# A change to a kernel

A Trainium2 kernel in Tile for eight cores. Each change is traced through the code before it is run; then its result is given, and at the end why.

## The inputs

From the reference program:

~~~python
kernel_name = 'mk_adj_resnorm_d2_adj_r2_981c21'
_drawn_inputs = setup_float32
def setup_float32(seed: int=0):
    np.random.seed(seed)
    _w = jnp.asarray
    def _rec_inputs():
        import jax
        import jax.numpy as jnp
        _gk = jax.random.key(0)
        x = -0.0002928 + 1 * jax.random.normal(jax.random.fold_in(_gk, 1), (4096, 256), jnp.float32)
        _a = jax.random.bernoulli(jax.random.fold_in(_gk, 2), 0.00195312, (4096, 4096))
        _a = jnp.logical_or(_a, jnp.eye(4096, dtype=bool))
        _af = _a.astype(jnp.float32)
        _af = _af * jax.random.uniform(jax.random.fold_in(_gk, 3), (4096, 4096), jnp.float32, 0.05, 1)
        adj = _af
        return (x, adj)
    x, adj = _rec_inputs()
    def _L0_gnn_setup():
        import jax, jax.numpy as jnp
        import numpy as np
        N_NODES = 4096
        DIM = 256
        key = jax.random.key(0)
        k1, k2, k3, k4 = jax.random.split(key, 4)
        x = jax.random.normal(k1, (N_NODES, DIM), dtype=jnp.float32)
        adj = jax.random.uniform(k2, (N_NODES, N_NODES), dtype=jnp.float32)
        bound = 1.0 / np.sqrt(DIM)
        W = jax.random.uniform(k3, (DIM, DIM), minval=-bound, maxval=bound, dtype=jnp.float32)
        b = jax.random.uniform(k4, (DIM,), minval=-bound, maxval=bound, dtype=jnp.float32)
        return {'x': x, 'adj': adj, 'W': W, 'b': b}
    _L0_gnn_all = _L0_gnn_setup()
    _L0_gnn_in = {k: v for k, v in _L0_gnn_all.items() if k in ('W', 'b')}
    del _L0_gnn_all
    def _L1_gnn_setup():
        import jax, jax.numpy as jnp
        import numpy as np
        N = 4096
        D = 256
        key = jax.random.key(0)
        ks = jax.random.split(key, 6)
        s = 1.0 / np.sqrt(D)
        return {'x': jax.random.normal(ks[0], (N, D), jnp.float32), 'spatial_encoding': jax.random.normal(ks[1], (N, N), jnp.float32), 'edge_encoding': jax.random.normal(ks[2], (N, N), jnp.float32), 'Wq': jax.random.normal(ks[3], (D, D), jnp.float32) * s, 'bq': jnp.zeros((D,), jnp.float32), 'Wk': jax.random.normal(ks[4], (D, D), jnp.float32) * s, 'bk': jnp.zeros((D,), jnp.float32), 'Wv': jax.random.normal(ks[5], (D, D), jnp.float32) * s, 'bv': jnp.zeros((D,), jnp.float32)}
    _L1_gnn_all = _L1_gnn_setup()
    _L1_gnn_in = {k: v for k, v in _L1_gnn_all.items() if k in ('Wq', 'bq', 'Wk', 'bk', 'Wv', 'bv')}
    del _L1_gnn_all
    return {'x': x, 'adj': adj, 'L0_gnn_W': _L0_gnn_in['W'], 'L0_gnn_b': _L0_gnn_in['b'], 'L1_gnn_Wq': _L1_gnn_in['Wq'], 'L1_gnn_bq': _L1_gnn_in['bq'], 'L1_gnn_Wk': _L1_gnn_in['Wk'], 'L1_gnn_bk': _L1_gnn_in['bk'], 'L1_gnn_Wv': _L1_gnn_in['Wv'], 'L1_gnn_bv': _L1_gnn_in['bv']}
def setup_float32(seed=0):
    import zlib
    import numpy as np
    out = dict(_drawn_inputs(seed))
    spreads = {'L1_gnn_bq': (0.0, 0.8), 'L1_gnn_bk': (0.0, 0.8), 'L1_gnn_bv': (0.0, 0.1)}
    factors = {}
    for name, (base, spread) in spreads.items():
        noise = np.random.default_rng([zlib.crc32(name.encode()), seed]).standard_normal(out[name].shape)
        drawn = base * np.exp(spread * noise) if base else spread * noise
        out[name] = jnp.asarray(drawn.astype(out[name].dtype))
    for name, factor in factors.items():
        out[name] = (out[name] * factor).astype(out[name].dtype)
    return out
def setup_inputs():
    return {k: jnp.asarray(v).astype(jnp.bfloat16) for k, v in setup_float32(0).items()}
~~~

## The kernel

This version passes the check below.

~~~python
from concourse import bass, mybir
from concourse.masks import make_identity
BF = mybir.dt.bfloat16
F32 = mybir.dt.float32
ACT = mybir.ActivationFunctionType
ALU = mybir.AluOpType
ET = mybir.EngineType
P = 128
N = 4096
D = 256
NC = 16
NB = 4
R = 8
GW = 2 * P + D + 2
ZLO = 1e-25
ZHI = 1e30
ALL_GOOD = 0x45800000
def input_shard_spec():
    return {}
def exact_max_pass(tc, cst, G, xs, ident, adj, out, big, accp, fp):
    nc = tc.nc
    xv = xs[:].rearrange("p c e d -> p (c e d)").rearrange("p (c n) -> p c n", c=2)
    xw = xv.rearrange("p c (a r h i e) -> p c h e a r i", a=4, r=R, h=2, i=32, e=2)
    for b in range(NB):
        for c in range(2):
            nc.vector.tensor_copy(
                xw[:, c, b // 2, b % 2],
                G[b][:, :, c * P:(c + 1) * P].rearrange("p r (a i) -> p a r i", a=4))
    with tc.For_i(0, N, P) as n:
        an = fp.tile([P, N], BF, name="f_an")
        nc.sync.dma_start(out=an[:], in_=adj[bass.ds(n, P), :])
        xt = fp.tile([P, 2, P], BF, name="f_xt")
        nc.vector.tensor_copy(xt[:], xv[:, :, bass.ds(n, P)])
        pq = big.tile([P, 2, P], F32, name="bg")
        for cd in range(2):
            for c in range(2):
                nc.tensor.matmul(pq[:, cd, :], cst["M"][:, c, cd * P:(cd + 1) * P], xt[:, c, :],
                                 start=(c == 0), stop=(c == 1))
        q = fp.tile([P, 2, P], BF, name="f_q")
        for cd in range(2):
            nc.scalar.activation(q[:, cd, :], pq[:, cd, :], ACT.Identity, bias=cst["cq"][:, cd:cd + 1])
        anv = an[:].rearrange("p (a r h i e) -> p r h e a i", a=4, r=R, h=2, i=32, e=2)
        sc = fp.tile([P, NB, R, P], F32, name="f_sc")
        for kb in range(NB):
            for r4 in range(0, R, 4):
                ps = big.tile([P, 4, P], F32, name="bg")
                for c in range(2):
                    nc.tensor.matmul(ps[:], q[:, c, :], G[kb][:, r4:r4 + 4, c * P:(c + 1) * P],
                                     start=(c == 0), stop=(c == 1))
                for k in range(4):
                    nc.vector.tensor_tensor(
                        sc[:, kb, r4 + k, :].rearrange("p (a i) -> p a i", a=4),
                        ps[:, k, :].rearrange("p (a i) -> p a i", a=4),
                        anv[:, r4 + k, kb // 2, kb % 2], ALU.add)
        m = fp.tile([P, 1], F32, name="f_m")
        nc.vector.tensor_reduce(m[:], sc[:].rearrange("p b r i -> p (b r i)"), mybir.AxisListType.X, ALU.max)
        nc.vector.tensor_scalar(m[:], m[:], -2.0, None, ALU.mult)
        pr = an[:].rearrange("p (t i) -> p t i", i=P)
        nc.scalar.activation(pr, sc[:].rearrange("p b r i -> p (b r) i"), ACT.Exp, scale=2.0, bias=m[:])
        av = accp.tile([P, D + 1], F32, name="acc")
        for kb in range(NB):
            for r4 in range(0, R, 4):
                pp = big.tile([P, 4, P], BF, name="bg")
                for k in range(4):
                    nc.tensor.transpose(pp[:, k, :], pr[:, kb * R + r4 + k, :], ident[:])
                pt = fp.tile([P, 4, P], BF, name="f_pt")
                nc.vector.tensor_copy(pt[:], pp[:])
                for k in range(4):
                    nc.tensor.matmul(av[:], pt[:, k, :], G[kb][:, r4 + k, D:2 * D + 1],
                                     start=(kb == 0 and r4 == 0 and k == 0),
                                     stop=(kb == NB - 1 and r4 == 4 and k == 3))
        px = big.tile([P, D], BF, name="bg")
        for c in range(2):
            nc.tensor.transpose(px[:, c * P:(c + 1) * P], xt[:, c, :], ident[:])
        h = fp.tile([P, D], F32, name="f_h")
        nc.vector.tensor_tensor(h[:], px[:], cst["bvb"][:], ALU.add)
        rz = fp.tile([P, 1], F32, name="f_rz")
        nc.vector.reciprocal(rz[:], av[:, D:D + 1])
        nc.vector.scalar_tensor_tensor(h[:], av[:, 0:D], rz[:], h[:], ALU.mult, ALU.add)
        st = fp.tile([P, 6], F32, name="f_st")
        nc.vector.bn_stats(st[:], h[:])
        mv = fp.tile([P, 2], F32, name="f_mv")
        nc.vector.bn_aggr(mv[:], st[:])
        rs = fp.tile([P, 1], F32, name="f_rs")
        nc.vector.tensor_scalar(rs[:], mv[:, 1:2], 1e-5, None, ALU.add)
        nc.gpsimd.tensor_tensor(rs[:], rs[:], cst["mhalf"][:], ALU.pow)
        o = fp.tile([P, D], BF, name="f_o")
        nc.vector.tensor_scalar(o[:], h[:], mv[:, 0:1], rs[:], ALU.subtract, ALU.mult)
        nc.sync.dma_start(out=out[bass.ds(n, P), :], in_=o[:])
def kernel(tc, ins, outs):
    nc = tc.nc
    x, adj = ins["x"], ins["adj"]
    out = outs[0]
    pid = nc.vector.partition_id()
    with (
        tc.sbuf_pool(name="const", bufs=1) as cp,
        tc.sbuf_pool(name="work", bufs=4) as wp,
        tc.sbuf_pool(name="pt", bufs=5) as ptp,
        tc.sbuf_pool(name="fb", bufs=1) as fp,
        tc.psum_pool(name="big", bufs=4) as big,
        tc.psum_pool(name="acc", bufs=4) as accp,
    ):
        G = [cp.tile([P, R, GW], BF, name=f"G{b}") for b in range(NB)]
        O = [cp.tile([P, R, D + 2], BF, name=f"O{b}") for b in range(NB)]
        cst = {}
        with tc.collective(
            replica_groups=[list(range(8))],
            shared_outs=[g[:] for g in G] + [o[:] for o in O],
            sems=2 * NB,
        ) as cc, tc.manual_schedule(engines={ET.PE, ET.DVE, ET.Activation, ET.SP, ET.Pool}):
            xs = cp.tile([P, NC, 2, D], BF, name="xs")
            xr = x.rearrange("(a c p e) d -> a p c (e d)", a=4, c=NC, p=32, e=2)
            adr = adj.rearrange("(ai r h p e) (aj n) -> r h aj p e ai n", ai=4, r=R, h=2, p=32, e=2, aj=4)
            adr = adr[bass.ds(nc.sync.partition_id(), 1)]
            wl = {}
            ann = {}
            def load_adj(h, lo, n):
                t = cp.tile([P, 2, 4, n], BF, name=f"adjn{h}_{lo}")
                for a in range(4):
                    nc.sync.dma_start(out=t[32 * a:32 * a + 32],
                                      in_=adr[:, h, a, :, :, :, lo:lo + n].rearrange("o p e a n -> p (o e) a n"))
                ann[h, lo] = t
            def load_x(q, lo, hi):
                s = slice(lo, hi)
                for a in range(4):
                    q.dma_start(out=xs[32 * a:32 * a + 32, s].rearrange("p c e d -> p c (e d)"),
                                in_=xr[a][:, s])
            def load_w(k):
                t = cp.tile([P, 2, D], BF, name=k + "_n")
                nc.sync.dma_start(out=t[:], in_=ins[k].rearrange("(c p) d -> p c d", p=P))
                wl[k] = t
            load_x(nc.scalar, 0, 4)
            load_adj(0, 0, 256)
            ident = cp.tile([P, P], BF, name="ident")
            make_identity(nc, ident[:])
            for k in range(4, 16, 4):
                load_adj(0, 64 * k, 256)
                load_x(nc.gpsimd, k, k + 4)
            load_w("L0_gnn_W")
            load_adj(1, 0, 512)
            load_w("L1_gnn_Wv")
            load_w("L1_gnn_Wq")
            load_w("L1_gnn_Wk")
            load_adj(1, 512, 512)
            b0 = cp.tile([1, D], BF, name="b0")
            nc.gpsimd.dma_start(out=b0[:], in_=ins["L0_gnn_b"].rearrange("(o d) -> o d", o=1))
            bv = cp.tile([1, D], BF, name="bv")
            nc.gpsimd.dma_start(out=bv[:], in_=ins["L1_gnn_bv"].rearrange("(o d) -> o d", o=1))
            bq = cp.tile([P, 2], BF, name="bq")
            nc.gpsimd.dma_start(out=bq[:], in_=ins["L1_gnn_bq"].rearrange("(c p) -> p c", p=P))
            warm = cp.tile([P, 512], BF, name="warm")
            nc.vector.memset(warm[:], 0.0)
            pw = big.tile([P, 512], F32, name="bg")
            for _ in range(14):
                nc.tensor.matmul(pw[:], warm[:, 0:P], warm[:], start=True, stop=True)
            onesc = cp.tile([P, 1], BF, name="onesc")
            nc.gpsimd.memset(onesc[:], 1.0)
            ones1 = cp.tile([1, P], BF, name="ones1")
            nc.gpsimd.memset(ones1[:], 1.0)
            mhalf = cp.tile([P, 1], F32, name="mhalf")
            nc.gpsimd.memset(mhalf[:], -0.5)
            cst["mhalf"] = mhalf
            wu = cp.tile([P, 1], F32, name="wu")
            nc.scalar.activation(wu[:], mhalf[:], ACT.Exp)
            def transpose_w(name):
                w = wl[name]
                t = cp.tile([P, 2, D], BF, name=name + "_t")
                ps = big.tile([P, 2, D], BF, name="bg")
                for cd in range(2):
                    for cr in range(2):
                        nc.tensor.transpose(ps[:, cd, cr * P:(cr + 1) * P], w[:, cr, cd * P:(cd + 1) * P], ident[:])
                nc.scalar.copy(t[:], ps[:])
                return t
            AT = cp.tile([P, NC, NB, P, 2], BF, name="AT")
            AT32 = AT[:].rearrange("p c b i e -> p c b (i e)").bitcast(F32)
            qT = cp.tile([P, 2, NB, P], BF, name="qT")
            x1b = cp.tile([P, NB, D], F32, name="x1b")
            x1s = {}
            def prep_w():
                cst["wt"] = transpose_w("L0_gnn_W")
            def prep_wv():
                cst["wvt"] = transpose_w("L1_gnn_Wv")
            def prep_m():
                wq, wk = wl["L1_gnn_Wq"], wl["L1_gnn_Wk"]
                M = cp.tile([P, 2, D], BF, name="M")
                ps = big.tile([P, 2, D], F32, name="bg")
                for cd in range(2):
                    for ce in range(2):
                        nc.tensor.matmul(ps[:, cd, :], wq[:, ce, cd * P:(cd + 1) * P], wk[:, ce, :],
                                         start=(ce == 0), stop=(ce == 1))
                nc.scalar.activation(M[:], ps[:], ACT.Copy, scale=1.0 / 32.0)
                cst["M"] = M
            def prep_c():
                wk = wl["L1_gnn_Wk"]
                cq = cp.tile([P, 2], F32, name="cq")
                ps = big.tile([P, 2], F32, name="bg")
                for cd in range(2):
                    for ce in range(2):
                        nc.tensor.matmul(ps[:, cd:cd + 1], wk[:, ce, cd * P:(cd + 1) * P], bq[:, ce:ce + 1],
                                         start=(ce == 0), stop=(ce == 1))
                nc.scalar.activation(cq[:], ps[:], ACT.Copy, scale=1.0 / 32.0)
                cst["cq"] = cq
            def prep_bv():
                bvb = cp.tile([P, D], F32, name="bvb")
                ps = big.tile([P, D], F32, name="bg")
                nc.tensor.matmul(ps[:], ones1[:], bv[:], start=True, stop=True)
                nc.scalar.copy(bvb[:], ps[:])
                cst["bvb"] = bvb
            def layernorm_stats(h):
                n = h.shape[1]
                mv = wp.tile([P, n, 2], F32, name="mv")
                rs = wp.tile([P, n], F32, name="rs")
                for k in range(n):
                    st = wp.tile([P, 6], F32, name="st")
                    nc.vector.bn_stats(st[:], h[:, k])
                    nc.vector.bn_aggr(mv[:, k], st[:])
                nc.vector.tensor_scalar(rs[:], mv[:, :, 1], 1e-5, None, ALU.add)
                nc.gpsimd.tensor_tensor(rs[:], rs[:], mhalf[:].to_broadcast([P, n]), ALU.pow)
                return mv, rs
            def layernorm_apply(h, mv, rs, dst, k=0):
                nc.vector.tensor_scalar(dst, h, mv[:, k, 0:1], rs[:, k:k + 1], ALU.subtract, ALU.mult)
            def T(h, lo, n):
                for e in range(2):
                    for a in range(0, 4, 512 // n):
                        s = slice(a, a + 512 // n)
                        nc.vector.transpose(
                            out=AT32[:, lo // 64:(lo + n) // 64, 2 * h + e, :].rearrange(
                                "p c (a j) -> p a c j", a=4)[:, s],
                            in_=ann[h, lo][:, e, s, :].bitcast(F32).rearrange("p a (c j) -> p a c j", j=32))
            agg = {}
            def A(h, lo, hi):
                if lo == 0:
                    agg[h] = [accp.tile([P, 2, P], F32, name="acc") for _ in range(2)]
                for c in range(lo, hi):
                    for e in range(2):
                        for d in range(2):
                            nc.tensor.matmul(agg[h][d][:], xs[:, c, e, d * P:(d + 1) * P],
                                             AT[:, c, 2 * h:2 * h + 2, :, e],
                                             start=(c == 0 and e == 0), stop=(c == NC - 1 and e == 1))
            def chain(h):
                st = {}
                def s1():
                    at = wp.tile([P, 2, 2, P], BF, name="aggt")
                    nc.scalar.copy(at[:, 0], agg[h][0][:])
                    nc.vector.tensor_copy(at[:, 1], agg[h][1][:])
                    st["at"] = at
                def s2():
                    po = big.tile([P, 2, D], F32, name="bg")
                    for e in range(2):
                        nc.tensor.matmul(po[:, e], ones1[:], b0[:], start=True, stop=False)
                        for c in range(2):
                            nc.tensor.matmul(po[:, e], st["at"][:, c, e], cst["wt"][:, c, :],
                                             start=False, stop=(c == 1))
                    hh = wp.tile([P, 2, D], F32, name="h")
                    nc.vector.scalar_tensor_tensor(
                        hh[:].rearrange("p e d -> p (e d)"), po[:].rearrange("p e d -> p (e d)"), 0.0,
                        xs[:, bass.ds(pid * 2 + h, 1)].rearrange("p o e d -> p (o e d)"), ALU.max, ALU.add)
                    st["h"] = hh
                    st["mv"], st["rs"] = layernorm_stats(hh)
                def s3():
                    x1 = cp.tile([P, 2, D], BF, name=f"x1_{h}")
                    for e in range(2):
                        layernorm_apply(st["h"][:, e], st["mv"], st["rs"], x1[:, e], e)
                    st["x1"] = x1
                    x1s[h] = x1
                def s4():
                    send = cp.tile([P, 2, GW], BF, name=f"send{h}")
                    nc.gpsimd.memset(send[:, :, 2 * D:], 1.0)
                    px = big.tile([P, 2, D], BF, name="bg")
                    for e in range(2):
                        for c in range(2):
                            nc.tensor.transpose(px[:, e, c * P:(c + 1) * P], st["x1"][:, e, c * P:(c + 1) * P],
                                                ident[:])
                    nc.scalar.copy(send[:, :, 0:D], px[:])
                    st["send"] = send
                def s5():
                    send = st["send"]
                    pv = big.tile([P, 2, D], F32, name="bg")
                    for e in range(2):
                        for c in range(2):
                            nc.tensor.matmul(pv[:, e, :], send[:, e, c * P:(c + 1) * P], cst["wvt"][:, c, :],
                                             start=(c == 0), stop=(c == 1))
                    for e in range(2):
                        b = 2 * h + e
                        nc.scalar.copy(send[:, e, D:2 * D], pv[:, e, :])
                        cc.remote_dma_broadcast_einops(G[b][:], send[:, e], remote_sem=cc.sems[b],
                                                       repeat="R p f -> S p R f")
                        cc.wait_inc(cc.sems[b], 16, acquire=[G[b][:]])
                    pq = big.tile([P, 2, 2, P], F32, name="bg")
                    for cd in range(2):
                        for c in range(2):
                            nc.tensor.matmul(pq[:, cd], cst["M"][:, c, cd * P:(cd + 1) * P],
                                             send[:, :, c * P:(c + 1) * P], start=(c == 0), stop=(c == 1))
                    for cd in range(2):
                        nc.scalar.activation(qT[:, cd, 2 * h:2 * h + 2, :], pq[:, cd], ACT.Identity,
                                             bias=cst["cq"][:, cd:cd + 1])
                return [s1, s2, s3, s4, s5]
            acc = {}
            def attn_steps(q0, nq, blocks, first, last):
                per = 4 // nq
                groups = [(b, r) for b in blocks for r in range(0, R, per)]
                res = []
                for n, (b, r) in enumerate(groups):
                    st = {}
                    def S(b=b, r=r, st=st):
                        ps = big.tile([P, per, nq, P], F32, name="bg")
                        for k in range(per):
                            for c in range(2):
                                nc.tensor.matmul(ps[:, k], G[b][:, r + k, c * P:(c + 1) * P], qT[:, c, q0:q0 + nq, :],
                                                 start=(c == 0), stop=(c == 1))
                        c0 = r * 2 + b // 2
                        nc.vector.tensor_tensor(ps[:], ps[:], AT[:, c0:c0 + per * 2 - 1:2, q0:q0 + nq, :, b % 2],
                                                ALU.add)
                        pt = ptp.tile([P, per, nq, P], BF, name="pt")
                        nc.scalar.activation(pt[:], ps[:], ACT.Exp, scale=2.0)
                        st["pt"] = pt
                    def V(b=b, r=r, st=st, n=n):
                        if first and n == 0:
                            for q in range(nq):
                                acc[q0 + q] = accp.tile([P, D + 1], F32, name="acc")
                        for k in range(per):
                            for q in range(nq):
                                nc.tensor.matmul(acc[q0 + q][:], st["pt"][:, k, q, :], G[b][:, r + k, D:2 * D + 1],
                                                 start=(first and n == 0 and k == 0),
                                                 stop=(last and n == len(groups) - 1 and k == per - 1))
                    res.append((S, V))
                return res
            outr = out.rearrange("(a r h p e) d -> a h e p r d", a=4, r=R, h=2, p=32)
            def epilogue(qb):
                st = {}
                def e1():
                    rz = wp.tile([P, 1], F32, name="rz")
                    nc.vector.reciprocal(rz[:], acc[qb][:, D:D + 1])
                    h = wp.tile([P, 1, D], F32, name="ho")
                    nc.vector.scalar_tensor_tensor(h[:, 0], acc[qb][:, 0:D], rz[:], x1b[:, qb, :], ALU.mult, ALU.add)
                    st["h"] = h
                    st["mv"], st["rs"] = layernorm_stats(h)
                    o = wp.tile([P, D + 2], BF, name="o")
                    ok = wp.tile([P, 1], F32, name="ok")
                    nc.vector.tensor_scalar(ok[:], acc[qb][:, D:D + 1], ZLO, None, ALU.is_ge)
                    nc.vector.scalar_tensor_tensor(o[:, D:D + 2], acc[qb][:, D:D + 1].to_broadcast([P, 2]), ZHI,
                                                   ok[:].to_broadcast([P, 2]), ALU.is_le, ALU.mult)
                    st["o"] = o
                def e2():
                    o = st["o"]
                    layernorm_apply(st["h"][:, 0], st["mv"], st["rs"], o[:, 0:D])
                    cc.remote_dma_broadcast_einops(O[qb][:], o[:], remote_sem=cc.sems[NB + qb],
                                                   repeat="R p f -> S p R f")
                    cc.wait_inc(cc.sems[NB + qb], 16, acquire=[O[qb][:]])
                    for a in range(4):
                        nc.sync.dma_start(out=outr[a, qb // 2, qb % 2], in_=O[qb][32 * a:32 * a + 32, :, 0:D])
                def e3():
                    if qb == 0:
                        cst["cnt"] = accp.tile([1, R], F32, name="acc")
                    nc.tensor.matmul(cst["cnt"][:], onesc[:], O[qb][:, :, D], start=(qb == 0), stop=(qb == NB - 1))
                    if qb == NB - 1:
                        tot = cp.tile([1, 1], F32, name="tot")
                        nc.vector.tensor_reduce(tot[:], cst["cnt"][:], mybir.AxisListType.X, ALU.add)
                        cst["tot"] = tot
                return [e1, e2, e3]
            c0, c1 = chain(0), chain(1)
            T(0, 0, 256)
            T(0, 256, 256)
            T(0, 512, 256)
            T(0, 768, 256)
            for k in range(0, 16, 4):
                A(0, k, k + 4)
            prep_w()
            c0[0]()
            prep_wv()
            c0[1]()
            prep_m()
            prep_c()
            prep_bv()
            T(1, 0, 512)
            A(1, 0, 8)
            c0[2]()
            c0[3]()
            T(1, 512, 512)
            A(1, 8, 12)
            c0[4]()
            A(1, 12, 16)
            c1[0]()
            def xb():
                for b in range(NB):
                    nc.gpsimd.tensor_tensor(x1b[:, b, :], x1s[b // 2][:, b % 2], cst["bvb"][:], ALU.add)
            LA = 3
            lo, hi = (0, 1), (2, 3)
            p1 = attn_steps(0, 2, lo, True, False)
            p2 = attn_steps(2, 1, lo, True, False)
            p3 = attn_steps(3, 1, lo, True, False)
            p4 = attn_steps(0, 2, hi, False, True)
            p5 = attn_steps(2, 1, hi, False, True)
            p6 = attn_steps(3, 1, hi, False, True)
            steps = p1 + p2 + p3 + p4 + p5 + p6
            ep = [epilogue(b) for b in range(NB)]
            n4 = len(p1 + p2 + p3 + p4)
            n5 = n4 + len(p5)
            extra = {1: [c1[1]], 5: [c1[2], c1[3]], 6: [c1[4], xb],
                     n4 + LA: [ep[0][0]], n4 + LA + 1: [ep[0][1], ep[1][0]], n4 + LA + 2: [ep[1][1]],
                     n5 + LA: [ep[2][0]], n5 + LA + 1: [ep[2][1]]}
            for n in range(len(steps) + LA):
                for f in extra.get(n, []):
                    f()
                if n < len(steps):
                    steps[n][0]()
                if n >= LA:
                    steps[n - LA][1]()
            ep[3][0]()
            ep[3][1]()
            for qb in range(NB):
                ep[qb][2]()
        good = nc.values_load(cst["tot"][:].bitcast(mybir.dt.int32))
        with tc.If(good != ALL_GOOD):
            exact_max_pass(tc, cst, G, xs, ident, adj, out, big, accp, fp)
~~~

## The check

Each version is built for the chip and then run in the instruction-level simulator with its race detector on. The run must end, and the outputs must be finite and agree with the reference within bounds. A version can fail by a data race, a semaphore race, a deadlock, NaN or inf, wrong values, a read of memory that it has not written, or a refusal by the build. The simulator fills memory that was never written with NaN and refuses most reads of bytes that still belong to an earlier tile. Tile gives a tile its slot at its first write; tiles of one tag take their slots in the order in which the code first writes them, while other ready work may be reordered; a deadlock over slots is found when the kernel is built.

## Change 1, to the kernel above

~~~diff
--- before.py
+++ after.py
@@ -210,10 +210,13 @@
                 n = h.shape[1]
                 mv = wp.tile([P, n, 2], F32, name="mv")
                 rs = wp.tile([P, n], F32, name="rs")
+                sts = []
                 for k in range(n):
-                    st = wp.tile([P, 6], F32, name="st")
+                    st = wp.tile([P, 6], F32, name=f"st{k}")
                     nc.vector.bn_stats(st[:], h[:, k])
-                    nc.vector.bn_aggr(mv[:, k], st[:])
+                    sts.append(st)
+                for k in range(n):
+                    nc.vector.bn_aggr(mv[:, k], sts[k][:])
                 nc.vector.tensor_scalar(rs[:], mv[:, :, 1], 1e-5, None, ALU.add)
                 nc.gpsimd.tensor_tensor(rs[:], rs[:], mhalf[:].to_broadcast([P, n]), ALU.pow)
                 return mv, rs
@@ -334,13 +337,16 @@
                     h = wp.tile([P, 1, D], F32, name="ho")
                     nc.vector.scalar_tensor_tensor(h[:, 0], acc[qb][:, 0:D], rz[:], x1b[:, qb, :], ALU.mult, ALU.add)
                     st["h"] = h
-                    st["mv"], st["rs"] = layernorm_stats(h)
                     o = wp.tile([P, D + 2], BF, name="o")
+                    z = wp.tile([P, 1], F32, name="z")
+                    nc.vector.tensor_copy(z[:], acc[qb][:, D:D + 1])
                     ok = wp.tile([P, 1], F32, name="ok")
-                    nc.vector.tensor_scalar(ok[:], acc[qb][:, D:D + 1], ZLO, None, ALU.is_ge)
-                    nc.vector.scalar_tensor_tensor(o[:, D:D + 2], acc[qb][:, D:D + 1].to_broadcast([P, 2]), ZHI,
-                                                   ok[:].to_broadcast([P, 2]), ALU.is_le, ALU.mult)
+                    nc.gpsimd.tensor_scalar(ok[:], z[:], ZLO, None, ALU.is_ge)
+                    nc.gpsimd.tensor_scalar(o[:, D:D + 1], z[:], ZHI, ok[:], ALU.is_le, ALU.mult)
+                    nc.gpsimd.memset(o[:, D + 1:D + 2], 0.0)
                     st["o"] = o
+                def e1b():
+                    st["mv"], st["rs"] = layernorm_stats(st["h"])
                 def e2():
                     o = st["o"]
                     layernorm_apply(st["h"][:, 0], st["mv"], st["rs"], o[:, 0:D])
@@ -357,29 +363,31 @@
                         tot = cp.tile([1, 1], F32, name="tot")
                         nc.vector.tensor_reduce(tot[:], cst["cnt"][:], mybir.AxisListType.X, ALU.add)
                         cst["tot"] = tot
-                return [e1, e2, e3]
+                return [e1, e1b, e2, e3]
             c0, c1 = chain(0), chain(1)
             T(0, 0, 256)
             T(0, 256, 256)
             T(0, 512, 256)
             T(0, 768, 256)
-            for k in range(0, 16, 4):
-                A(0, k, k + 4)
+            A(0, 0, 4)
+            A(0, 4, 8)
+            A(0, 8, 12)
             prep_w()
+            A(0, 12, 16)
+            T(1, 0, 512)
             c0[0]()
+            c0[1]()
             prep_wv()
-            c0[1]()
             prep_m()
             prep_c()
             prep_bv()
-            T(1, 0, 512)
             A(1, 0, 8)
             c0[2]()
             c0[3]()
             T(1, 512, 512)
-            A(1, 8, 12)
+            A(1, 8, 10)
             c0[4]()
-            A(1, 12, 16)
+            A(1, 10, 16)
             c1[0]()
             def xb():
                 for b in range(NB):
@@ -397,8 +405,9 @@
             n4 = len(p1 + p2 + p3 + p4)
             n5 = n4 + len(p5)
             extra = {1: [c1[1]], 5: [c1[2], c1[3]], 6: [c1[4], xb],
-                     n4 + LA: [ep[0][0]], n4 + LA + 1: [ep[0][1], ep[1][0]], n4 + LA + 2: [ep[1][1]],
-                     n5 + LA: [ep[2][0]], n5 + LA + 1: [ep[2][1]]}
+                     n4 + LA: [ep[0][0]], n4 + LA + 1: [ep[0][1]], n4 + LA + 2: [ep[1][0]], n4 + LA + 3: [ep[0][2], ep[1][1]],
+                     n4 + LA + 4: [ep[1][2]],
+                     n5 + LA: [ep[2][0]], n5 + LA + 1: [ep[2][1]], n5 + LA + 2: [ep[2][2]]}
             for n in range(len(steps) + LA):
                 for f in extra.get(n, []):
                     f()
@@ -408,8 +417,9 @@
                     steps[n - LA][1]()
             ep[3][0]()
             ep[3][1]()
+            ep[3][2]()
             for qb in range(NB):
-                ep[qb][2]()
+                ep[qb][3]()
         good = nc.values_load(cst["tot"][:].bitcast(mybir.dt.int32))
         with tc.If(good != ALL_GOOD):
             exact_max_pass(tc, cst, G, xs, ident, adj, out, big, accp, fp)
~~~

### Trace

1. The diff, in order.
 - `layernorm_stats`: tag `st` becomes `st0` and `st1` in `work` (4 slots); all `bn_stats` come first, then all `bn_aggr`.
 - `e1`: a new `z` tile takes the denominator from PSUM. The range test moves to the Pool engine, and column D+1 of `o` becomes 0.0. The stats call moves into a new `e1b`.
 - The return list grows to `[e1, e1b, e2, e3]`.
 - Prelude: `prep_w`, `T(1, 0, 512)`, `c0[1]`, `prep_wv` and the `A` pieces change order.
 - `extra` gets new keys and new indices.
 - The tail calls `ep[3][2]` and then `ep[qb][3]`.

2. Stats tags. `layernorm_stats` is called for chains 0 and 1 with n=2 and for four epilogues with n=1. `st0` therefore has 6 first writes on 4 slots and `st1` has 2. The fifth `st0` waits for chain 0's `nc.vector.bn_aggr(mv[:, k], sts[k][:])`, which stands much earlier on the Vector queue. Within a call, k=0 and k=1 have different tags, so no slot waits on a later instruction. This closes.

3. `z` and the Pool operands. Does Pool touch PSUM, which the Trainium skill's PSUM page rules out? `nc.vector.tensor_copy(z[:], acc[qb][:, D:D + 1])` moves the value to SBUF first. Both Pool ops read `z`, and the second also reads `ok`; these are fp32 [P,1] tiles in SBUF. The second computes (z <= ZHI) * ok, the same predicate as before, into bf16 column D. The memset fills column D+1, and `e2` fills 0:D, so all 258 columns of `o` have a writer. `ok` is written and read by Pool on the same partitions, and Tile tracks the dependency. The Trainium skill does not say whether `is_le` with an immediate followed by a pointer scalar is barred on Pool; the operands are well formed.

4. Space. `z` adds 4 x 32 B and `st1` adds 4 x 32 B, so 256 B in all. The printed tiles add up to about: `const` 154,624, `pt` 5,120, `work` 19,200, `fb` 28,320, which is 207,264 B. With the growth it is 207,520, against roughly 212,992. It fits.

5. Prelude order. `A(0, 12, 16)` carries c=15, so both stops precede `c0[0]`, which reads `agg[0]`. `c0[1]` needs `cst["wt"]`, set by `prep_w` earlier. `cst["wvt"]`, `cst["M"]` and `cst["cq"]` are first used in `c0[4]`, after `prep_wv`, `prep_m` and `prep_c`. `A(1, 0, 8)` reads AT columns 0..7 of half 1, written by `T(1, 0, 512)` (lo//64=0 to 8). `A(1, 8, 10)` and `A(1, 10, 16)` follow `T(1, 512, 512)`, and together with `A(1, 0, 8)` they cover c=0..15 once, with one start and one stop. `T(1, 0, 512)` ahead of `c0[0]` on the Vector queue waits only for a load on the sync queue, so no cycle forms.

6. PSUM slots. Tag `acc` has first writes agg[0] twice, agg[1] twice, acc[0] to acc[3], then `cnt`. `cnt` takes acc[0]'s slot, whose last readers (reciprocal, the multiply-add, the `z` copy) are in `ep[0][0]`, before the tail. Tag `big` keeps short uses with readers written right behind them. Nothing stalls.

7. The `extra` table in real numbers. With `per = 4 // nq`: `p1` has per=2, so 2 blocks x 4 = 8 steps. `p2` and `p3` have per=4, so 2 x 2 = 4 each. `p4` has 8, `p5` 4 and `p6` 4. Hence n4 = 8+4+4+8 = 24, n5 = 24+4 = 28, and there are 32 steps. LA = 3.
 - `n4 + LA` = 27: `ep[0][0]`. The last V of `p4` (step 23) ran at n=26, so acc[0] and acc[1] are complete.
 - 28: `ep[0][1]`. 29: `ep[1][0]`. 30: `ep[0][2], ep[1][1]`.
 - `n4 + LA + 4` = 31: `ep[1][2]`.
 - `n5 + LA` = 31: `ep[2][0]`. 32: `ep[2][1]`. 33: `ep[2][2]`.

8. Do two entries share key 31? Yes: `n4 + LA + 4` and `n5 + LA` both evaluate to 31, because `len(p5)` is 4. A Python dict literal keeps the later value, so `extra[31]` is `[ep[2][0]]` alone. `ep[1][2]` is dropped without any message. In the old table the keys were 27, 28, 29, 31, 32, with no clash.

9. Is `ep[1][2]` called elsewhere? The tail calls `ep[3][0]`, `ep[3][1]`, `ep[3][2]` and then `ep[qb][3]` for all qb. No other line calls it. So for qb=1, `e2` is never traced. There is no `layernorm_apply` into that `o`, no `cc.remote_dma_broadcast_einops(O[1]...)`, no `cc.wait_inc(cc.sems[5], 16, acquire=[O[1][:]])`, and no four stores of `outr[a, 0, 1]`.

10. What meets this first? The tail's `ep[1][3]` runs `nc.tensor.matmul(cst["cnt"][:], onesc[:], O[qb][:, :, D], ...)` with qb=1. The only writer of O[1] on any core was the dropped broadcast, since all cores run the same code. The matmul reads 8 columns of SBUF that nothing wrote, on every schedule. No wait on `cc.sems[5]` was traced, so nothing hangs there.

11. Later consequences. If the read returned the NaN fill, `cnt` and `tot` would be NaN, `good != ALL_GOOD` would hold, and `exact_max_pass` would rewrite all of `out`. Wrong or missing output rows are thus not the first sign; the unwritten read comes before the branch.

12. Weighing. The tag, operand, space and order changes close. The key collision at 31 is certain by arithmetic and leaves O[1] unwritten before a matmul reads it. The forecast is failure by a read of never-written memory; NaN appearing on the way is the second reading of the same event.

Verdict before the run: it reads memory that it has not written, or goes out of bounds (chance of passing: 3 in 100).

### Result

The version read memory that it had not written, or went out of bounds.

~~~text
concourse.bass_interp.WorkerFailure: Worker process crashed during simulation: 6 (exit code 1), 7 (exit code 1)
Worker 6 raised RuntimeError: Attempt to read data for sbuf tensor O1_119 (id: 11) accessed memory that's uninitialized
(The other workers' errors are in this exception's `raised`, and on stderr.)
~~~

## Trying a fix

Steps 7 to 10 hold: both keys equal 31, so `ep[1][2]`, qb=1's `e2`, is lost. That call broadcasts into `O[1]`, the message's `O1_119` (id: 11), which `ep[1][3]` reads. Workers 6 and 7 are named; every core runs the same code.

~~~diff
--- before.py
+++ after.py
@@ -407,6 +407,5 @@
             extra = {1: [c1[1]], 5: [c1[2], c1[3]], 6: [c1[4], xb],
                      n4 + LA: [ep[0][0]], n4 + LA + 1: [ep[0][1]], n4 + LA + 2: [ep[1][0]], n4 + LA + 3: [ep[0][2], ep[1][1]],
-                     n4 + LA + 4: [ep[1][2]],
-                     n5 + LA: [ep[2][0]], n5 + LA + 1: [ep[2][1]], n5 + LA + 2: [ep[2][2]]}
+                     n5 + LA: [ep[1][2], ep[2][0]], n5 + LA + 1: [ep[2][1]], n5 + LA + 2: [ep[2][2]]}
             for n in range(len(steps) + LA):
                 for f in extra.get(n, []):
~~~

Keys become 1, 5, 6, 27 to 31, 32 and 33, all distinct and below 35, so every epilogue part runs once. `O[1]` is broadcast and its count of 16 announced before `ep[1][3]`. No tile or byte is added. The flags still sum to 4096, which is `ALL_GOOD`. The remaining risk is a fault in the Pool range test or the reordered prelude that the early stop hid. Chance of passing: 92 in 100.

The patched version passed the check.

The run confirms that `ep[1][2]` at 31 fills `O[1]` before `ep[1][3]` reads it; the patched version was not run on a chip. The patch cures the fault and gives up nothing of the change: the call keeps its number, ahead of `ep[2][0]`. The pass does not show that the flags sum to 4096, since `exact_max_pass` could also produce a right `out`. The Pool range test and the reordered prelude passed together.

## Why change 1 failed

The rule is Python's: a dict literal keeps the later value of a repeated key. Before the change the `n4` keys ended at 29, two below `n5 + LA`; `len(p5)` = 4 left room for four consecutive keys, and the change asked for a fifth.

A chip would be harmed (not run): block 1's rows are never stored by the fast path. Whether `exact_max_pass` rewrites them depends on stale bytes. If those sum to the expected count, the rows stay missing.

The trace in hindsight. The forecast before the first run was right, and steps 8 to 10 decided it. Recounted: 32 steps, n4 24, n5 28, `cc.sems[5]` and 8 columns all hold, as does the space total of 207,520.

Step 6's "Nothing stalls" is broader than its work: only `cnt` was traced, and the `acc` list leaves out `av` of `exact_max_pass`. Its sentence on `big` is not true of the warm-up tile `pw`, which no line reads. Step 3 left open whether Pool takes `is_le` with a pointer scalar. The failing run reached simulation, so the build accepted it, the slots and the space. The patched version's pass leaves the flag's values unsettled, because the branch to `exact_max_pass` can hide a wrong one. Step 11's NaN course was conditional, and the checker stopped before it. No second fault showed.

To carry over. When a change adds computed keys to a dict literal that schedules calls, evaluate every key with the real lengths and confirm they differ. Then confirm each listed call still happens, above all one holding the only write of a buffer.
